# Pool-engine ordering around the per-batch clearing of the layer-1 max rows, in a two-layer cross-attention kernel with hand-placed semaphores

A Trainium2 kernel in raw Bass, reviewed for correctness before it was run.

## The reference

~~~python
import numpy as np
import jax
import jax.numpy as jnp
def _softmax(x, axis=-1):
    return jax.nn.softmax(x, axis=axis)
def _gelu(x):
    return jax.nn.gelu(x, approximate=True)
def _silu(x):
    return jax.nn.silu(x)
def _sigmoid(x):
    return jax.nn.sigmoid(x)
def _layernorm(x, axis=-1, eps=1e-05):
    m = jnp.mean(x, axis=axis, keepdims=True)
    v = jnp.var(x, axis=axis, keepdims=True)
    return (x - m) / jnp.sqrt(v + eps)
def _scatter_add(tgt, idx, src, axis=0):
    return tgt.at[idx].add(src)
def _segment_sum(src, seg, n):
    return jax.ops.segment_sum(src, seg, n)
kernel_name = 'mk_xattn_seq_d2_seqx_r8_13e8ea'
def setup_inputs(seed: int=0):
    np.random.seed(seed)
    _w = jnp.asarray
    def _rec_inputs():
        import jax
        import jax.numpy as jnp
        _rk = jax.random.key(seed)
        x = 7.22e-05 + 1 * jax.random.normal(jax.random.fold_in(_rk, 1), (4, 256, 256), jnp.float32)
        _lenS = 256 - jax.random.randint(jax.random.fold_in(_rk, 7), (4,), 0, max(1, 256 // 4) + 1, jnp.int32)
        _lenS2 = 512 - jax.random.randint(jax.random.fold_in(_rk, 8), (4,), 0, max(1, 512 // 4) + 1, jnp.int32)
        _ctx_2048P = jax.random.normal(jax.random.fold_in(_rk, 11), (4, 16, 256), jnp.float32)
        _ctx_2048c = jax.random.dirichlet(jax.random.fold_in(_rk, 511), 0.3 * jnp.ones((16,), jnp.float32), (4, 512))
        _ctx_2048t = jnp.einsum('bsk,bkd->bsd', _ctx_2048c, _ctx_2048P)
        _ctx_2048t = _ctx_2048t * jax.lax.rsqrt(jnp.mean(jnp.square(_ctx_2048t)) + 1e-12) * 0.953939
        ctx_2048 = 4.13588e-05 + 0.999923 * (_ctx_2048t + 0.3 * jax.random.normal(jax.random.fold_in(_rk, 611), (4, 512, 256), jnp.float32))
        _validS = jnp.arange(256)[None, :] < _lenS[:, None]
        _validS2 = jnp.arange(512)[None, :] < _lenS2[:, None]
        _causal = jnp.tril(jnp.ones((256, 256), dtype=bool))
        mask_Bx1xSxS2_ff0 = jnp.where(jnp.ones((4, 1, 256, 512), dtype=bool), 0.0, -1000000000.0).astype(jnp.float32)
        mask_BxS2_bf1 = jnp.ones((4, 512), dtype=bool)
        return (x, ctx_2048, mask_Bx1xSxS2_ff0, mask_BxS2_bf1)
    x, ctx_2048, mask_Bx1xSxS2_ff0, mask_BxS2_bf1 = _rec_inputs()
    def _L0_xattn_setup():
        import jax, jax.numpy as jnp
        import numpy as np
        H = 256
        NH = 32
        KVH = 8
        HD = H // NH
        GROUPS = NH // KVH
        EPS = 1e-06
        B, L, S = (4, 128, 128)
        def _gqa_forward(hidden_state, encoder_hidden_state, encoder_attention_mask, Wq, bq, Wk, bk, Wv, bv, Wo, bo, gamma, beta):
            b, l, _ = hidden_state.shape
            s = encoder_hidden_state.shape[1]
            q = hidden_state @ Wq + bq
            k = encoder_hidden_state @ Wk + bk
            v = encoder_hidden_state @ Wv + bv
            q = q.reshape(b, l, KVH, GROUPS, HD).transpose(0, 2, 3, 1, 4)
            k = k.reshape(b, s, KVH, HD).transpose(0, 2, 1, 3)
            v = v.reshape(b, s, KVH, HD).transpose(0, 2, 1, 3)
            scale = 1.0 / jnp.sqrt(jnp.asarray(HD, q.dtype))
            scores = jnp.einsum('bkgld,bksd->bkgls', q, k) * scale
            scores = scores + encoder_attention_mask[:, :, None, :, :]
            attn = jax.nn.softmax(scores, axis=-1)
            out = jnp.einsum('bkgls,bksd->bkgld', attn, v)
            out = out.transpose(0, 3, 1, 2, 4).reshape(b, l, H)
            out = out @ Wo + bo
            x = out + hidden_state
            mu = jnp.mean(x, axis=-1, keepdims=True)
            var = jnp.var(x, axis=-1, keepdims=True)
            return (x - mu) * jax.lax.rsqrt(var + EPS) * gamma + beta
        key = jax.random.key(seed)
        ks = jax.random.split(key, 12)
        sd = 0.02
        return {'hidden_state': jax.random.normal(ks[0], (B, L, H), jnp.float32), 'encoder_hidden_state': jax.random.normal(ks[1], (B, S, H), jnp.float32), 'encoder_attention_mask': jnp.zeros((B, 1, L, S), jnp.float32), 'Wq': jax.random.normal(ks[2], (H, H), jnp.float32) * sd, 'bq': jnp.zeros((H,), jnp.float32), 'Wk': jax.random.normal(ks[3], (H, KVH * HD), jnp.float32) * sd, 'bk': jnp.zeros((KVH * HD,), jnp.float32), 'Wv': jax.random.normal(ks[4], (H, KVH * HD), jnp.float32) * sd, 'bv': jnp.zeros((KVH * HD,), jnp.float32), 'Wo': jax.random.normal(ks[5], (H, H), jnp.float32) * sd, 'bo': jnp.zeros((H,), jnp.float32), 'gamma': jnp.ones((H,), jnp.float32), 'beta': jnp.zeros((H,), jnp.float32)}
    _L0_xattn_all = _L0_xattn_setup()
    _L0_xattn_in = {k: v for k, v in _L0_xattn_all.items() if k in ('Wq', 'bq', 'Wk', 'bk', 'Wv', 'bv', 'Wo', 'bo', 'gamma', 'beta')}
    del _L0_xattn_all
    def _L1_xattn_setup():
        import jax, jax.numpy as jnp
        import numpy as np
        D = 256
        H = 16
        HD = D // H
        INNER = 4 * D
        EPS = 1e-05
        def layer_norm(x, w, b):
            mu = jnp.mean(x, axis=-1, keepdims=True)
            var = jnp.mean(jnp.square(x - mu), axis=-1, keepdims=True)
            return (x - mu) * jax.lax.rsqrt(var + EPS) * w + b
        key = jax.random.key(seed)
        ks = jax.random.split(key, 12)
        B, LQ, LK = (4, 128, 256)
        std = 0.02
        inp = {'hidden_states': jax.random.normal(ks[0], (B, LQ, D), jnp.float32), 'encoder_hidden_states': jax.random.normal(ks[1], (B, LK, D), jnp.float32), 'encoder_attention_mask': jnp.ones((B, LK), dtype=bool), 'ln1_w': jnp.ones((D,), jnp.float32), 'ln1_b': jnp.zeros((D,), jnp.float32), 'q_w': jax.random.normal(ks[2], (D, D), jnp.float32) * std, 'q_b': jnp.zeros((D,), jnp.float32), 'k_w': jax.random.normal(ks[3], (D, D), jnp.float32) * std, 'k_b': jnp.zeros((D,), jnp.float32), 'v_w': jax.random.normal(ks[4], (D, D), jnp.float32) * std, 'v_b': jnp.zeros((D,), jnp.float32), 'cproj_w': jax.random.normal(ks[5], (D, D), jnp.float32) * std, 'cproj_b': jnp.zeros((D,), jnp.float32), 'ln2_w': jnp.ones((D,), jnp.float32), 'ln2_b': jnp.zeros((D,), jnp.float32), 'fc_w': jax.random.normal(ks[6], (D, INNER), jnp.float32) * std, 'fc_b': jnp.zeros((INNER,), jnp.float32), 'proj_w': jax.random.normal(ks[7], (INNER, D), jnp.float32) * std, 'proj_b': jnp.zeros((D,), jnp.float32)}
        return inp
    _L1_xattn_all = _L1_xattn_setup()
    _L1_xattn_in = {k: v for k, v in _L1_xattn_all.items() if k in ('ln1_w', 'ln1_b', 'q_w', 'q_b', 'k_w', 'k_b', 'v_w', 'v_b', 'cproj_w', 'cproj_b', 'ln2_w', 'ln2_b', 'fc_w', 'fc_b', 'proj_w', 'proj_b')}
    del _L1_xattn_all
    return {'x': x, 'ctx_2048': ctx_2048, 'mask_Bx1xSxS2_ff0': mask_Bx1xSxS2_ff0, 'mask_BxS2_bf1': mask_BxS2_bf1, 'L0_xattn_Wq': _L0_xattn_in['Wq'], 'L0_xattn_bq': _L0_xattn_in['bq'], 'L0_xattn_Wk': _L0_xattn_in['Wk'], 'L0_xattn_bk': _L0_xattn_in['bk'], 'L0_xattn_Wv': _L0_xattn_in['Wv'], 'L0_xattn_bv': _L0_xattn_in['bv'], 'L0_xattn_Wo': _L0_xattn_in['Wo'], 'L0_xattn_bo': _L0_xattn_in['bo'], 'L0_xattn_gamma': _L0_xattn_in['gamma'], 'L0_xattn_beta': _L0_xattn_in['beta'], 'L1_xattn_ln1_w': _L1_xattn_in['ln1_w'], 'L1_xattn_ln1_b': _L1_xattn_in['ln1_b'], 'L1_xattn_q_w': _L1_xattn_in['q_w'], 'L1_xattn_q_b': _L1_xattn_in['q_b'], 'L1_xattn_k_w': _L1_xattn_in['k_w'], 'L1_xattn_k_b': _L1_xattn_in['k_b'], 'L1_xattn_v_w': _L1_xattn_in['v_w'], 'L1_xattn_v_b': _L1_xattn_in['v_b'], 'L1_xattn_cproj_w': _L1_xattn_in['cproj_w'], 'L1_xattn_cproj_b': _L1_xattn_in['cproj_b'], 'L1_xattn_ln2_w': _L1_xattn_in['ln2_w'], 'L1_xattn_ln2_b': _L1_xattn_in['ln2_b'], 'L1_xattn_fc_w': _L1_xattn_in['fc_w'], 'L1_xattn_fc_b': _L1_xattn_in['fc_b'], 'L1_xattn_proj_w': _L1_xattn_in['proj_w'], 'L1_xattn_proj_b': _L1_xattn_in['proj_b']}
def reference(x, ctx_2048, mask_Bx1xSxS2_ff0, mask_BxS2_bf1, L0_xattn_Wq, L0_xattn_bq, L0_xattn_Wk, L0_xattn_bk, L0_xattn_Wv, L0_xattn_bv, L0_xattn_Wo, L0_xattn_bo, L0_xattn_gamma, L0_xattn_beta, L1_xattn_ln1_w, L1_xattn_ln1_b, L1_xattn_q_w, L1_xattn_q_b, L1_xattn_k_w, L1_xattn_k_b, L1_xattn_v_w, L1_xattn_v_b, L1_xattn_cproj_w, L1_xattn_cproj_b, L1_xattn_ln2_w, L1_xattn_ln2_b, L1_xattn_fc_w, L1_xattn_fc_b, L1_xattn_proj_w, L1_xattn_proj_b):
    import jax
    import jax.numpy as jnp
    def _L0_xattn_ref(hidden_state, encoder_hidden_state, encoder_attention_mask, Wq, bq, Wk, bk, Wv, bv, Wo, bo, gamma, beta):
        import jax, jax.numpy as jnp
        import numpy as np
        H = 256
        NH = 32
        KVH = 8
        HD = H // NH
        GROUPS = NH // KVH
        EPS = 1e-06
        B, L, S = (4, 128, 128)
        def _gqa_forward(hidden_state, encoder_hidden_state, encoder_attention_mask, Wq, bq, Wk, bk, Wv, bv, Wo, bo, gamma, beta):
            b, l, _ = hidden_state.shape
            s = encoder_hidden_state.shape[1]
            q = hidden_state @ Wq + bq
            k = encoder_hidden_state @ Wk + bk
            v = encoder_hidden_state @ Wv + bv
            q = q.reshape(b, l, KVH, GROUPS, HD).transpose(0, 2, 3, 1, 4)
            k = k.reshape(b, s, KVH, HD).transpose(0, 2, 1, 3)
            v = v.reshape(b, s, KVH, HD).transpose(0, 2, 1, 3)
            scale = 1.0 / jnp.sqrt(jnp.asarray(HD, q.dtype))
            scores = jnp.einsum('bkgld,bksd->bkgls', q, k) * scale
            scores = scores + encoder_attention_mask[:, :, None, :, :]
            attn = jax.nn.softmax(scores, axis=-1)
            out = jnp.einsum('bkgls,bksd->bkgld', attn, v)
            out = out.transpose(0, 3, 1, 2, 4).reshape(b, l, H)
            out = out @ Wo + bo
            x = out + hidden_state
            mu = jnp.mean(x, axis=-1, keepdims=True)
            var = jnp.var(x, axis=-1, keepdims=True)
            return (x - mu) * jax.lax.rsqrt(var + EPS) * gamma + beta
        return _gqa_forward(hidden_state, encoder_hidden_state, encoder_attention_mask, Wq, bq, Wk, bk, Wv, bv, Wo, bo, gamma, beta)
    def _L1_xattn_ref(hidden_states, encoder_hidden_states, encoder_attention_mask, ln1_w, ln1_b, q_w, q_b, k_w, k_b, v_w, v_b, cproj_w, cproj_b, ln2_w, ln2_b, fc_w, fc_b, proj_w, proj_b):
        import jax, jax.numpy as jnp
        import numpy as np
        D = 256
        H = 16
        HD = D // H
        INNER = 4 * D
        EPS = 1e-05
        def layer_norm(x, w, b):
            mu = jnp.mean(x, axis=-1, keepdims=True)
            var = jnp.mean(jnp.square(x - mu), axis=-1, keepdims=True)
            return (x - mu) * jax.lax.rsqrt(var + EPS) * w + b
        B, LQ, _ = hidden_states.shape
        LK = encoder_hidden_states.shape[1]
        residual = hidden_states
        x = layer_norm(hidden_states, ln1_w, ln1_b)
        q = (x @ q_w + q_b).reshape(B, LQ, H, HD).transpose(0, 2, 1, 3)
        k = (encoder_hidden_states @ k_w + k_b).reshape(B, LK, H, HD).transpose(0, 2, 1, 3)
        v = (encoder_hidden_states @ v_w + v_b).reshape(B, LK, H, HD).transpose(0, 2, 1, 3)
        scale = 1.0 / np.sqrt(HD).astype(np.float32)
        scores = jnp.einsum('bhqd,bhkd->bhqk', q, k) * scale
        mask = encoder_attention_mask[:, None, None, :]
        mask_value = jnp.finfo(scores.dtype).min
        scores = jnp.where(mask, scores, mask_value)
        attn = jax.nn.softmax(scores, axis=-1)
        out = jnp.einsum('bhqk,bhkd->bhqd', attn, v)
        out = out.transpose(0, 2, 1, 3).reshape(B, LQ, D)
        out = out @ cproj_w + cproj_b
        hidden = out + residual
        residual = hidden
        y = layer_norm(hidden, ln2_w, ln2_b)
        y = jax.nn.gelu(y @ fc_w + fc_b, approximate=True)
        y = y @ proj_w + proj_b
        return residual + y
    x = _L0_xattn_ref(x, ctx_2048, mask_Bx1xSxS2_ff0, L0_xattn_Wq, L0_xattn_bq, L0_xattn_Wk, L0_xattn_bk, L0_xattn_Wv, L0_xattn_bv, L0_xattn_Wo, L0_xattn_bo, L0_xattn_gamma, L0_xattn_beta)
    x = _L1_xattn_ref(x, ctx_2048, mask_BxS2_bf1, L1_xattn_ln1_w, L1_xattn_ln1_b, L1_xattn_q_w, L1_xattn_q_b, L1_xattn_k_w, L1_xattn_k_b, L1_xattn_v_w, L1_xattn_v_b, L1_xattn_cproj_w, L1_xattn_cproj_b, L1_xattn_ln2_w, L1_xattn_ln2_b, L1_xattn_fc_w, L1_xattn_fc_b, L1_xattn_proj_w, L1_xattn_proj_b)
    return x
_drawn_inputs = setup_inputs
def setup_inputs(seed=0):
    import zlib
    import numpy as np
    out = dict(_drawn_inputs(seed))
    spreads = {'L0_xattn_bq': (0.0, 0.8),
     'L0_xattn_bk': (0.0, 0.8),
     'L0_xattn_bv': (0.0, 0.1),
     'L0_xattn_bo': (0.0, 0.1),
     'L0_xattn_gamma': (1.0, 0.2),
     'L0_xattn_beta': (0.0, 0.1),
     'L1_xattn_ln1_w': (1.0, 0.6),
     'L1_xattn_ln1_b': (0.0, 0.8),
     'L1_xattn_q_b': (0.0, 0.8),
     'L1_xattn_k_b': (0.0, 0.8),
     'L1_xattn_v_b': (0.0, 0.277),
     'L1_xattn_cproj_b': (0.0, 0.1),
     'L1_xattn_ln2_w': (1.0, 0.6),
     'L1_xattn_ln2_b': (0.0, 0.8),
     'L1_xattn_fc_b': (0.0, 0.1),
     'L1_xattn_proj_b': (0.0, 0.1)}
    factors = {'L0_xattn_Wq': 8.0, 'L0_xattn_Wk': 8.0, 'L1_xattn_q_w': 8.0, 'L1_xattn_k_w': 8.0}
    for name, (base, spread) in spreads.items():
        noise = np.random.default_rng([zlib.crc32(name.encode()), seed]).standard_normal(out[name].shape)
        drawn = base * np.exp(spread * noise) if base else spread * noise
        out[name] = jnp.asarray(drawn.astype(out[name].dtype))
    for name, factor in factors.items():
        out[name] = (out[name] * factor).astype(out[name].dtype)
    return out
~~~

## The kernel before

This version failed with a data race:

~~~text
RaceCondition: Serialization hazard (Pool instruction with Q7 core 6 writing SBUF partitions 96-111 then Pool instruction with Q7 core 0 writing SBUF partitions 96-111): the earlier instruction is Pool instruction #35 and engine Pool is only synchronized with Pool instructions through #34 when the current instruction issues; two Q7 cores both reading, or both writing, the same 16 SBUF partitions at the same time can corrupt data and hang the Pool engine (seen on trn2 hardware). Make the Pool engine wait for the earlier instruction's completion before it issues the current one.
Earlier instruction:
I-477 :  PL TensorTensor wait:S[pool_step]>=6 out=[dt.bfloat16@parts_set+2560:[[3072, 128], [1, 256]]] in=[dt.float32@pres_set+512:[[1024, 128], [1, 256]], dt.bfloat16@parts_set+2048:[[3072, 128], [1, 256]]] op=AluOpType.subtract  update:S[parts_ready]++1
Current instruction:
I-478 :  PL Memset out=[dt.bfloat16@qs1_set+393216:[[4096, 3], [1, 4096]]] mode=Const constant=0  update:S[max_rows_cleared]++1
~~~

~~~python
from contextlib import ExitStack
import numpy as np
import concourse.bass as bass
from concourse import mybir
ALU = mybir.AluOpType
ACT = mybir.ActivationFunctionType
AX = mybir.AxisListType
F32 = mybir.dt.float32
BF16 = mybir.dt.bfloat16
I32 = mybir.dt.int32
U8 = mybir.dt.uint8
B, LQ, LK, D = 4, 256, 512, 256
P = 128
QT, KT, C = LQ // P, LK // P, D // P
INNER = 4 * D
FT = INNER // P
HD = (8, 16)
NH = (32, 16)
NG = (8, 16)
KF = tuple(g * d for g, d in zip(NG, HD))
UH = 8
NU = tuple(h // UH for h in NH)
UNITS = sum(NU)
STEPS = 4
BANKS = 4
LAG = 6
VW = 32
Q_PART = (0, 0, 0, 1, 1, 2)
K_PART = (0, 1, 2, 0, 1, 0)
PAIRS = len(Q_PART)
PROD = tuple(PAIRS * d for d in HD)
M_ROW = PROD
MASK_ROW = 99
S_ROWS = (PROD[0], MASK_ROW + 1)
ST_ROWS = tuple(m + 3 for m in M_ROW)
SCALE = tuple(float(d) ** -0.5 for d in HD)
FAR = float(2.0 ** 127)
EPS = (1e-6, 1e-5, 1e-5)
COL = {}
for _n, _w in (("bq0", C), ("bk0", 1), ("bv0", C), ("bq1", C), ("bk1", C), ("bv1", C), ("ln1w", C), ("ln1b", C),
               ("ln2w", C), ("ln2b", C), ("fcb", FT)):
    COL[_n] = (sum(w for _, w in COL.values()), _w)
NCOL = sum(w for _, w in COL.values())
ROW = {n: i for i, n in enumerate(("bo", "gamma", "beta", "cb", "pb"))}
def build(nc, xT, x, ctxT, mask, keymask, keymaskT, Wq0, Wk0, Wv, Wo0, Wq1, Wk1, Wc1, fcw, pjw, cols, rows, eye, out):
    with ExitStack() as ctx:
        def sb(name, shape, dt=F32):
            return ctx.enter_context(nc.sbuf_tensor(name, shape, dt))
        def sem(name):
            return ctx.enter_context(nc.semaphore(name))
        wq0 = sb("wq0", [P, C, D])
        wk0 = sb("wk0", [P, C, KF[0]])
        wv = sb("wv", [P, C, KF[0] + KF[1]])
        wo0 = sb("wo0", [P, C, D])
        wq1 = sb("wq1", [P, C, D])
        wk1 = sb("wk1", [P, C, D])
        wc1 = sb("wc1", [P, C, D])
        wfc = sb("wfc", [P, C, INNER])
        wpj = sb("wpj", [P, FT, D])
        col = sb("col", [P, NCOL])
        row = sb("row", [P, len(ROW), D])
        ident = sb("ident", [P, P])
        identb = sb("identb", [P, P], BF16)
        colq = sb("colq", [P, 2, C])
        bvb = sb("bvb", [P, 2, C, P])
        c0 = sb("c0", [P, 2, D])
        halfm = sb("halfm", [P, QT])
        mkp = sb("mkp", [P, 3, B * QT, LK], BF16)
        mabs = sb("mabs", [P, 1])
        flag = sb("flag", [1, 1])
        kmrow8 = sb("kmrow8", [1, B * LK], U8)
        kmrow = sb("kmrow", [1, B, LK], BF16)
        kmcol8 = sb("kmcol8", [P, B * KT], U8)
        kmcol = sb("kmcol", [P, B * KT])
        cxT = sb("cxT", [P, C, LK])
        xTs = sb("xTs", [P, C, LQ])
        xs = sb("xs", [P, QT, D])
        xr = sb("xr", [P, QT, D])
        pf = sb("pf", [P, 2, LK])
        pres = sb("pres", [P, 2, LK])
        parts = sb("parts", [P, 2, 3, LK], BF16)
        ks = (sb("ks0", [P, NG[0], LK], BF16), sb("ks1", [P, NG[1], LK], BF16))
        qs = (sb("qs0", [P, NH[0], LQ], BF16), sb("qs1", [P, NH[1], LQ], BF16))
        vs = (sb("vs0", [P, KT, NG[0], VW]), sb("vs1", [P, KT, NG[1], VW]))
        mx = sb("mx", [P, 2, 2 * UH])
        mres = sb("mres", [2 * UH, 2, P])
        mparts = sb("mparts", [2 * UH, 2, 3, P], BF16)
        pt = sb("pt", [P, 3, BANKS, LK])
        mk = pt[:].rearrange("p s j k -> p (s j) k")[:, 0:B * QT, :]
        oT = sb("oT", [P, 2, LK])
        rec = sb("rec", [P, 2, 2, QT, 4])
        att = sb("att", [P, QT, D])
        fT = sb("fT", [P, C, LQ])
        h0 = sb("h0", [P, QT, D])
        z = sb("z", [P, QT, D])
        x1 = sb("x1", [P, QT, D])
        x1r = sb("x1r", [P, QT, D])
        h1 = h0
        h1r = x1r
        st6 = sb("st6", [P, QT, 6])
        mv = sb("mv", [P, 3, QT, 2])
        ve = sb("ve", [P, 3, QT])
        rstd = sb("rstd", [P, 3, QT])
        g = sb("g", [P, FT, LQ])
        y = sb("y", [P, QT, D])
        sc = [ctx.enter_context(nc.psum_tensor(f"sc{i}", [P, LK], F32)) for i in range(2)]
        stb = [ctx.enter_context(nc.psum_tensor(f"st{i}", [P, LK], F32)) for i in range(3)]
        outp = ctx.enter_context(nc.psum_tensor("outp", [P, LK], F32))
        misc = [ctx.enter_context(nc.psum_tensor(f"misc{i}", [P, LK], F32)) for i in range(2)]
        kd = tuple(nc.dram_tensor(f"kd{l}", [B, PROD[l], NG[l], LK], BF16).ap() for l in range(2))
        qd = tuple(nc.dram_tensor(f"qd{l}", [B, PROD[l], NH[l], LQ], BF16).ap() for l in range(2))
        W_COUNT = (4, 2, 3, 3)
        s_w = [sem(f"weights_in{i}") for i in range(4)]
        s_mask = sem("mask_in")
        s_km = sem("keymask_in")
        s_pinit = sem("pool_setup_step")
        s_kmr = sem("keymask_row_ready")
        s_const = sem("consts_ready")
        s_c0p = sem("c0_product")
        s_fl = sem("flag_steps")
        s_mks = sem("mask_split_steps")
        s_mkp = sem("mask_parts")
        s_ctx = sem("ctx_in")
        s_xT = sem("xT_in")
        s_x = sem("x_in")
        s_xr = sem("xr_ready")
        s_mf = [sem(f"misc_full{i}") for i in range(2)]
        s_me = [sem(f"misc_free{i}") for i in range(2)]
        s_pt = sem("parts_ready")
        s_pool = sem("pool_step")
        s_dve = sem("dve_step")
        s_wr = [sem(f"stack_written{i}") for i in range(2)]
        s_ks = [sem(f"keys_in{l}") for l in range(2)]
        s_qs = [sem(f"queries_in{l}") for l in range(2)]
        s_qz = sem("max_rows_cleared")
        s_sf = sem("scores_full")
        s_sr = sem("scores_reduced")
        s_tf = sem("shifted_full")
        s_ex = sem("exp_done")
        s_pv = sem("pv_done")
        s_oe = sem("out_evacuated")
        s_mp = sem("max_parts_ready")
        s_mi = [sem(f"max_in{i}") for i in range(2)]
        s_mv = sem("moments_ready")
        s_rs = sem("rstd_ready")
        s_z = sem("normed_ready")
        s_x1 = sem("x1_ready")
        s_x1r = sem("x1r_ready")
        s_h1r = sem("h1r_ready")
        s_out = sem("out_written")
        order = (["k0", "q0"] + [f"v{t}" for t in range(KT)] + ["k1_0", "k1_1"]
                 + ["m0_0", "m0_1", "o0_0", "m0_2", "o0_1", "m0_3", "o0_2", "o0_3"] + ["a0", "w0", "y1", "q1"]
                 + ["m1_0", "m1_1", "o1_0", "o1_1"] + ["a1", "w1", "y2"] + [f"f{i}" for i in range(FT // 2)] + ["pj"])
        place = {n: (i % 2, i // 2) for i, n in enumerate(order)}
        assert len(order) % 2 == 0
        PER = len(order) // 2
        def full(eng, b, n):
            bank, i = place[n]
            eng.wait_ge(s_mf[bank], b * PER + i + 2)
            return misc[bank]
        def take(eng, b, n):
            bank, i = place[n]
            eng.wait_ge(s_me[bank], b * PER + i + 1)
            return misc[bank]
        def filled(ins, n):
            ins.then_inc(s_mf[place[n][0]], 1)
        def freed(ins, n):
            return ins.then_inc(s_me[place[n][0]], 1)
        def emptied(eng, b, *names):
            for n in names:
                bank, i = place[n]
                eng.wait_ge(s_me[bank], b * PER + i + 2)
        class Chain:
            def __init__(self, s, per_batch, before=0):
                self.s, self.n, self.k, self.at = s, per_batch, 0, before
            def start(self, b):
                self.b, self.k = b, 0
            def link(self, eng, ins):
                ins.then_inc(self.s, 1)
                self.k += 1
                eng.wait_ge(self.s, self.b * self.n + self.k + self.at)
            def end(self):
                assert self.k == self.n, (self.k, self.n)
        PARTS = ["k0", "q0_0", "q0_1", "k1_0", "k1_1", "q1_0", "q1_1"]
        NP = len(PARTS)
        FROM = ["k0", "q0", "q0", "k1_0", "k1_1", "q1", "q1"]
        WR = PAIRS * 16
        IN_SLOT = [(NP + 1) // 2, NP // 2]
        def rows_of(n):
            l = int(n[1])
            return KF[0] if n == "k0" else P
        def unit_no(layer, b, u):
            return b * UNITS + (NU[0] if layer else 0) + u
        def m_uses(layer, b, u):
            return b * (UNITS // 2) + (NU[0] // 2 if layer else 0) + u // 2
        def c1(n, c=0, rows=P):
            k = COL[n][0] + c
            return col[0:rows, k:k + 1]
        def await_(eng, s, value):
            if value > 0:
                eng.wait_ge(s, value)
        block = ctx.enter_context(nc.Block())
        @block.sync
        def _(sp):
            def load_ctx(b):
                sp.dma_start(cxT[:], ctxT[bass.ds(b, 1)].rearrange("o (c p) k -> p (o c) k", p=P)).then_inc(s_ctx, 16)
            def load_xT(b):
                sp.dma_start(xTs[:], xT[bass.ds(b, 1)].rearrange("o (c p) q -> p (o c) q", p=P)).then_inc(s_xT, 16)
            def load_x(b):
                sp.dma_start(xs[:], x[bass.ds(b, 1)].rearrange("o (t p) d -> p (o t) d", p=P)).then_inc(s_x, 16)
            load_ctx(0)
            load_xT(0)
            sp.dma_start(mk, mask.rearrange("b (t p) k -> p (b t) k", p=P)).then_inc(s_mask, 16)
            load_x(0)
            def write(b, i, dst, part_of, h, nh, d, n):
                sp.wait_ge(s_pt, b * NP + i + 1)
                for k in range(PAIRS):
                    to = dst[bass.ds(b, 1), k * d:(k + 1) * d, h:h + nh, :].rearrange("o d h t -> (o h) d t")
                    sp.dma_start(to, parts[0:nh * d, i % 2, part_of[k], 0:n]).then_inc(s_wr[i % 2], 16)
            def written(b, i):
                for s in range(2):
                    n = (i - s) // 2 + 1
                    sp.wait_ge(s_wr[s], (b * IN_SLOT[s] + n) * WR)
            def read(b, tile, src, l, s):
                sp.dma_start(tile[0:PROD[l]], src[bass.ds(b, 1)].rearrange("o r h t -> (o r) h t")).then_inc(s, 16)
            def max_rows(layer, b, u):
                sp.wait_ge(s_mp, unit_no(layer, b, u) + 1)
                for i in range(3):
                    r = M_ROW[layer] + i
                    sp.dma_start(qs[layer][r:r + 1, u * UH:(u + 1) * UH, :],
                                 mparts[:, u % 2, i, :]).then_inc(s_mi[u % 2], 16)
            for b in range(B):
                write(b, 0, kd[0], K_PART, 0, NG[0], HD[0], LK)
                write(b, 1, qd[0], Q_PART, 0, 16, HD[0], LQ)
                write(b, 2, qd[0], Q_PART, 16, 16, HD[0], LQ)
                written(b, 2)
                read(b, ks[0], kd[0], 0, s_ks[0])
                read(b, qs[0], qd[0], 0, s_qs[0])
                write(b, 3, kd[1], K_PART, 0, 8, HD[1], LK)
                write(b, 4, kd[1], K_PART, 8, 8, HD[1], LK)
                written(b, 4)
                read(b, ks[1], kd[1], 1, s_ks[1])
                sp.wait_ge(s_kmr, 1)
                sp.dma_start(ks[1][MASK_ROW:MASK_ROW + 1, :, :],
                             kmrow[0:1, bass.ds(b, 1), :].to_broadcast([1, NG[1], LK])).then_inc(s_ks[1], 16)
                if b < B - 1:
                    full(sp, b, "k1_1")
                    nb = b + 1
                    load_ctx(nb)
                    load_xT(nb)
                    sp.wait_ge(s_xr, b + 1)
                    load_x(nb)
                for u in range(NU[0]):
                    max_rows(0, b, u)
                write(b, 5, qd[1], Q_PART, 0, 8, HD[1], LQ)
                write(b, 6, qd[1], Q_PART, 8, 8, HD[1], LQ)
                written(b, 6)
                read(b, qs[1], qd[1], 1, s_qs[1])
                for u in range(NU[1]):
                    max_rows(1, b, u)
                emptied(sp, b, "pj")
                sp.dma_start(out[bass.ds(b, 1)].rearrange("o (t p) d -> p (o t) d", p=P), y[:]).then_inc(s_out, 16)
            sp.wait_ge(s_out, 16 * B)
        @block.gpsimd
        def _(pool):
            chain = Chain(s_pool, NP * 3 + 3)
            setup = Chain(s_pinit, 0)
            setup.start(0)
            setup.link(pool, pool.memset(vs[0][:], 0.0))
            setup.link(pool, pool.memset(vs[1][:], 0.0))
            setup.link(pool, pool.memset(halfm[:], -0.5))
            for l in range(2):
                setup.link(pool, pool.memset(vs[l][:, :, :, HD[l]:HD[l] + 1], 1.0))
            setup.link(pool, pool.memset(ks[0][32:64], 1.0))
            setup.link(pool, pool.memset(ks[1][96:MASK_ROW + 1], 1.0))
            setup.link(pool, pool.memset(qs[1][96:MASK_ROW + 1], 1.0))
            pool.wait_ge(s_km, 32)
            setup.link(pool, pool.tensor_scalar(kmcol[:], kmcol8[:], FAR, -FAR, ALU.mult, ALU.add))
            pool.tensor_scalar(kmrow[:].rearrange("o b k -> o (b k)"), kmrow8[:], FAR, -FAR, ALU.mult,
                               ALU.add).then_inc(s_kmr, 1)
            pool.wait_ge(s_kmr, 1)
            pool.wait_ge(s_w[0], 16 * W_COUNT[0])
            pool.tensor_copy(identb[:], ident[:])
            for l, n in enumerate(("bq0", "bq1")):
                k = COL[n][0]
                pool.tensor_scalar(colq[:, l, :], col[:, k:k + C], SCALE[l], None, ALU.mult)
            for l, n in enumerate(("bv0", "bv1")):
                for c in range(C):
                    last = pool.tensor_copy(bvb[:, l, c, :], c1(n, c).to_broadcast([P, P]))
            last.then_inc(s_const, 1)
            def split(b, i, n):
                s, r = i % 2, rows_of(PARTS[i])
                emptied(pool, b, FROM[i])
                await_(pool, s_wr[s], (b * IN_SLOT[s] + i // 2) * WR)
                a, left, p3 = pf[0:r, s, 0:n], pres[0:r, s, 0:n], parts[0:r, s, :, 0:n]
                chain.link(pool, pool.tensor_copy(p3[:, 0], a))
                chain.link(pool, pool.tensor_tensor(left, a, p3[:, 0], ALU.subtract))
                chain.link(pool, pool.tensor_copy(p3[:, 1], left))
                pool.tensor_tensor(p3[:, 2], left, p3[:, 1], ALU.subtract).then_inc(s_pt, 1)
            def inv_std(b, i):
                pool.wait_ge(s_mv, 3 * b + i + 1)
                chain.link(pool, pool.tensor_scalar(ve[:, i, :], mv[:, i, :, 1], EPS[i], None, ALU.add))
                pool.tensor_tensor(rstd[:, i, :], ve[:, i, :], halfm[:], ALU.pow).then_inc(s_rs, 1)
            def split_mask():
                pool.wait_ge(s_mask, 16)
                pool.wait_ge(s_fl, 1)
                pool.tensor_scalar(mk, mk, -FAR, FAR, ALU.max, ALU.min).then_inc(s_mks, 1)
                pool.wait_ge(s_mks, 1)
                pool.tensor_copy(mkp[:, 0], mk).then_inc(s_mks, 1)
                pool.wait_ge(s_mks, 2)
                pool.tensor_tensor(mk, mk, mkp[:, 0], ALU.subtract).then_inc(s_mks, 1)
                pool.wait_ge(s_mks, 3)
                pool.tensor_copy(mkp[:, 1], mk).then_inc(s_mks, 1)
                pool.wait_ge(s_mks, 4)
                pool.tensor_tensor(mkp[:, 2], mk, mkp[:, 1], ALU.subtract).then_inc(s_mkp, 1)
            split_mask()
            for b in range(B):
                chain.start(b)
                split(b, 0, LK)
                split(b, 1, LQ)
                await_(pool, s_pv, b * UNITS * STEPS)
                pool.memset(qs[1][96:MASK_ROW], 0.0).then_inc(s_qz, 1)
                split(b, 2, LQ)
                split(b, 3, LK)
                split(b, 4, LK)
                pool.wait_ge(s_x, 16 * b + 16)
                pool.wait_ge(s_me[0], 1)
                pool.tensor_tensor(xr[:], xs[:], c0[:, 0:1, :].to_broadcast([P, QT, D]), ALU.add).then_inc(s_xr, 1)
                inv_std(b, 0)
                inv_std(b, 1)
                pool.wait_ge(s_x1, b + 1)
                pool.tensor_tensor(x1r[:], x1[:], c0[:, 1:2, :].to_broadcast([P, QT, D]), ALU.add).then_inc(s_x1r, 1)
                split(b, 5, LQ)
                split(b, 6, LQ)
                inv_std(b, 2)
                emptied(pool, b, "w1")
                pool.tensor_tensor(h1r[:], h1[:], row[:, ROW["pb"]:ROW["pb"] + 1, :].to_broadcast([P, QT, D]),
                                   ALU.add).then_inc(s_h1r, 1)
                chain.end()
        @block.vector
        def _(dve):
            chain = Chain(s_dve, UNITS * 3 + 3 + 2)
            dve.wait_ge(s_mask, 16)
            dve.tensor_reduce(mabs[:], mk, AX.XY, ALU.max, apply_absolute_value=True).then_inc(s_fl, 1)
            dve.wait_ge(s_mf[1], 1)
            dve.tensor_reduce(flag[:], misc[1][0:1, 0:P], AX.X, ALU.max).then_inc(s_me[1], 1)
            dve.wait_ge(s_mf[0], 1)
            for l, n in enumerate(("bo", "cb")):
                last = dve.tensor_tensor(c0[:, l, :], misc[0][:, l * D:(l + 1) * D], row[:, ROW[n], :], ALU.add)
            last.then_inc(s_me[0], 1)
            def values(b, t):
                m = full(dve, b, f"v{t}")
                if t == 0:
                    await_(dve, s_pv, b * UNITS * STEPS)
                dve.tensor_copy(vs[0][:, t, :, 0:HD[0]], m[:, 0:KF[0]].rearrange("p (g d) -> p g d", d=HD[0]))
                ins = dve.tensor_copy(vs[1][:, t, :, 0:HD[1]],
                                      m[:, KF[0]:KF[0] + KF[1]].rearrange("p (g d) -> p g d", d=HD[1]))
                freed(ins, f"v{t}")
            def maxima(layer, b, u, q):
                n0 = unit_no(layer, b, u) * STEPS * BANKS + q * BANKS
                for i in range(BANKS):
                    dve.wait_ge(s_sf, n0 + i + 1)
                    k = q * BANKS + i
                    dve.tensor_reduce(mx[:, u % 2, k:k + 1], sc[i % 2][:], AX.X, ALU.max,
                                      negate=True).then_inc(s_sr, 1)
            def split_maxima(layer, b, u):
                m = full(dve, b, f"m{layer}_{u}")[0:2 * UH, 0:P]
                s = u % 2
                await_(dve, s_mi[s], m_uses(layer, b, u) * 48)
                chain.link(dve, dve.tensor_copy(mparts[:, s, 0, :], m))
                ins = dve.tensor_tensor(mres[:, s, :], m, mparts[:, s, 0, :], ALU.subtract)
                freed(ins, f"m{layer}_{u}")
                emptied(dve, b, f"m{layer}_{u}")
                chain.link(dve, dve.tensor_copy(mparts[:, s, 1, :], mres[:, s, :]))
                dve.tensor_tensor(mparts[:, s, 2, :], mres[:, s, :], mparts[:, s, 1, :],
                                  ALU.subtract).then_inc(s_mp, 1)
            def normalise(layer, b, u):
                d = HD[layer]
                m = full(dve, b, f"o{layer}_{u}")
                v = m[:].rearrange("p (h t j w) -> p h t j w", h=2, t=QT, w=VW)
                r = rec[:, u % 2]
                chain.link(dve, dve.reciprocal(r.rearrange("p h t j -> p (h t) j"),
                                               m[:].rearrange("p (a j w) -> p a j w", a=2 * QT, w=VW)[:, :, :, d]))
                a = att[:, :, u * UH * d:(u + 1) * UH * d].rearrange("p t (j h d) -> p h t j d", h=2, d=d)
                for h in range(2):
                    ins = dve.tensor_tensor(a[:, h], v[:, h, :, :, 0:d],
                                            r[:, h].unsqueeze(3).to_broadcast([P, QT, 4, d]), ALU.mult)
                freed(ins, f"o{layer}_{u}")
            def moments(b, i, src):
                for t in range(QT):
                    ins = dve.bn_stats(st6[:, t, :], src[:, t, :])
                chain.link(dve, ins)
                for t in range(QT):
                    ins = dve.bn_aggr(mv[:, i, t, :], st6[:, t, :])
                ins.then_inc(s_mv, 1)
            def centre(b, i, src):
                dve.wait_ge(s_rs, 3 * b + i + 1)
                for t in range(QT):
                    ins = dve.tensor_scalar(z[:, t, :], src[:, t, :], mv[:, i, t, 0:1], rstd[:, i, t:t + 1],
                                            ALU.subtract, ALU.mult)
                return ins
            def attention(layer, b):
                nu = NU[layer]
                for t in range(nu * STEPS + LAG + 3):
                    if t < nu * STEPS:
                        maxima(layer, b, t // STEPS, t % STEPS)
                    if t % STEPS == 0 and 0 < t <= nu * STEPS:
                        split_maxima(layer, b, t // STEPS - 1)
                    v = t - LAG - 2
                    if v >= 0 and v % STEPS == 0 and v // STEPS >= 1:
                        normalise(layer, b, v // STEPS - 1)
            def rowb(n):
                return row[:, ROW[n]:ROW[n] + 1, :].to_broadcast([P, QT, D])
            for b in range(B):
                chain.start(b)
                for t in range(KT):
                    values(b, t)
                attention(0, b)
                m = full(dve, b, "w0")
                dve.wait_ge(s_xr, b + 1)
                ins = dve.tensor_tensor(h0[:].rearrange("p t d -> p (t d)"), m[:], xr[:].rearrange("p t d -> p (t d)"), ALU.add)
                freed(ins, "w0")
                emptied(dve, b, "w0")
                moments(b, 0, h0)
                chain.link(dve, centre(b, 0, h0))
                chain.link(dve, dve.tensor_tensor(h0[:], z[:], rowb("gamma"), ALU.mult))
                await_(dve, s_x1r, b)
                dve.tensor_tensor(x1[:], h0[:], rowb("beta"), ALU.add).then_inc(s_x1, 1)
                dve.wait_ge(s_x1, b + 1)
                moments(b, 1, x1)
                centre(b, 1, x1).then_inc(s_z, 1)
                attention(1, b)
                m = full(dve, b, "w1")
                dve.wait_ge(s_x1r, b + 1)
                await_(dve, s_h1r, b)
                ins = dve.tensor_tensor(h1[:].rearrange("p t d -> p (t d)"), m[:], x1r[:].rearrange("p t d -> p (t d)"), ALU.add)
                freed(ins, "w1")
                emptied(dve, b, "w1")
                moments(b, 2, h1)
                centre(b, 2, h1).then_inc(s_z, 1)
                m = full(dve, b, "pj")
                dve.wait_ge(s_h1r, b + 1)
                await_(dve, s_out, 16 * b)
                ins = dve.tensor_tensor(y[:].rearrange("p t d -> p (t d)"), m[:], h1r[:].rearrange("p t d -> p (t d)"), ALU.add)
                freed(ins, "pj")
                chain.end()
        @block.scalar
        def _(act):
            def load(i, tile, src):
                act.dma_start(tile[:], src).then_inc(s_w[i], 16)
            load(0, col, cols)
            load(0, wk0, Wk0.rearrange("(c p) n -> p c n", p=P))
            load(0, wq0, Wq0.rearrange("(c p) n -> p c n", p=P))
            load(0, ident, eye)
            load(1, wv, Wv.rearrange("(c p) n -> p c n", p=P))
            load(1, wk1, Wk1.rearrange("(c p) n -> p c n", p=P))
            act.dma_start(kmcol8[:], keymaskT).then_inc(s_km, 16)
            act.dma_start(kmrow8[:], keymask).then_inc(s_km, 16)
            load(2, wo0, Wo0.rearrange("(c p) n -> p c n", p=P))
            load(2, wc1, Wc1.rearrange("(c p) n -> p c n", p=P))
            load(2, row, rows.to_broadcast([P, len(ROW), D]))
            load(3, wq1, Wq1.rearrange("(c p) n -> p c n", p=P))
            load(3, wfc, fcw.rearrange("(c p) n -> p c n", p=P))
            load(3, wpj, pjw.rearrange("(c p) n -> p c n", p=P))
            def project(b, i, n, psum, rows, width, bias, scale=1.0):
                await_(act, s_pt, b * NP + max(i - 1, 0))
                ins = act.activation(pf[0:rows, i % 2, 0:width], psum, ACT.Identity, bias=bias, scale=scale)
                return ins
            def exps(layer, b, u, kt):
                n0 = unit_no(layer, b, u) * STEPS * BANKS + kt * BANKS
                step = unit_no(layer, b, u) * STEPS + kt
                local = ((NU[0] if layer else 0) + u) * STEPS + kt
                for j in range(BANKS):
                    act.wait_ge(s_tf, n0 + j + 1)
                    if j == 0:
                        await_(act, s_pv, step - 2)
                    bank = (local * BANKS + j) % 3
                    bias = kmcol[:, bass.ds(b * KT + kt, 1)] if layer else 0.0
                    act.activation(pt[:, local % 3, j, :], stb[bank][:], ACT.Exp, bias=bias).then_inc(s_ex, 1)
            def evacuate(layer, b, u):
                U = unit_no(layer, b, u)
                act.wait_ge(s_pv, U * STEPS + STEPS)
                act.copy(oT[:, u % 2, :], outp[:]).then_inc(s_oe, 1)
            def attention(layer, b):
                nu = NU[layer]
                for s in range(nu * STEPS + 2):
                    if s < nu * STEPS:
                        exps(layer, b, s // STEPS, s % STEPS)
                    if s % STEPS == 1 and s > STEPS:
                        evacuate(layer, b, s // STEPS - 1)
            act.wait_ge(s_const, 1)
            for b in range(B):
                m = full(act, b, "k0")
                freed(project(b, 0, "k0", m[0:KF[0], 0:LK], KF[0], LK, c1("bk0", rows=KF[0])), "k0")
                m = full(act, b, "q0")
                for c in range(C):
                    ins = project(b, 1 + c, "q0", m[:, c * LQ:(c + 1) * LQ], P, LQ, colq[:, 0, c:c + 1], SCALE[0])
                freed(ins, "q0")
                for c in range(C):
                    m = full(act, b, f"k1_{c}")
                    freed(project(b, 3 + c, "k1", m[:, 0:LK], P, LK, c1("bk1", c)), f"k1_{c}")
                attention(0, b)
                m = full(act, b, "a0")
                freed(act.copy(fT[:].rearrange("p c q -> p (c q)"), m[:]), "a0")
                m = full(act, b, "y1")
                for c in range(C):
                    ins = act.activation(fT[:, c, :], m[:, c * LQ:(c + 1) * LQ], ACT.Identity, bias=c1("ln1b", c),
                                         scale=c1("ln1w", c))
                freed(ins, "y1")
                m = full(act, b, "q1")
                for c in range(C):
                    ins = project(b, 5 + c, "q1", m[:, c * LQ:(c + 1) * LQ], P, LQ, colq[:, 1, c:c + 1], SCALE[1])
                freed(ins, "q1")
                attention(1, b)
                m = full(act, b, "a1")
                freed(act.copy(fT[:].rearrange("p c q -> p (c q)"), m[:]), "a1")
                m = full(act, b, "y2")
                for c in range(C):
                    ins = act.activation(fT[:, c, :], m[:, c * LQ:(c + 1) * LQ], ACT.Identity, bias=c1("ln2b", c),
                                         scale=c1("ln2w", c))
                freed(ins, "y2")
                for i in range(FT // 2):
                    m = full(act, b, f"f{i}")
                    for k in range(2):
                        ins = act.activation(g[:, 2 * i + k, :], m[:, k * LQ:(k + 1) * LQ], ACT.Gelu_apprx_tanh,
                                             bias=c1("fcb", 2 * i + k))
                    freed(ins, f"f{i}")
        @block.tensor
        def _(pe):
            pe.wait_ge(s_w[0], 16 * W_COUNT[0])
            pe.wait_ge(s_fl, 1)
            pe.transpose(misc[1][0:1, 0:P], mabs[:], ident[:]).then_inc(s_mf[1], 1)
            pe.wait_ge(s_const, 1)
            pe.wait_ge(s_w[2], 16 * W_COUNT[2])
            for l, w in enumerate((wo0, wc1)):
                for c in range(C):
                    ins = pe.matmul(misc[0][:, l * D:(l + 1) * D], bvb[:, l, c, :], w[:, c, :], start=c == 0, stop=c == C - 1)
            ins.then_inc(s_mf[0], 1)
            pe.wait_ge(s_me[1], 1)
            masked = pe.value_load(flag[0:1, 0:1].bitcast(I32))
            def product(out_, pairs):
                for i, (l, r) in enumerate(pairs):
                    ins = pe.matmul(out_, l, r, start=i == 0, stop=i == len(pairs) - 1)
                return ins
            def scores(layer, b, u, q, add_mask):
                n0 = unit_no(layer, b, u) * STEPS * BANKS + q * BANKS
                R = S_ROWS[layer]
                if q == 0 and u == 0:
                    pe.wait_ge(s_ks[layer], 16 * (1 + layer) * (b + 1))
                    pe.wait_ge(s_qs[layer], 16 * (b + 1))
                    if layer:
                        pe.wait_ge(s_qz, b + 1)
                for i in range(BANKS):
                    k = q * BANKS + i
                    h, t = u * UH + k // QT, k % QT
                    await_(pe, s_sr, n0 + i - 1)
                    more = add_mask and layer == 0
                    ins = pe.matmul(sc[i % 2][:], qs[layer][0:R, h, t * P:(t + 1) * P],
                                    ks[layer][0:R, h * NG[layer] // NH[layer], :], start=True, stop=not more)
                    if more:
                        for p in range(3):
                            ins = pe.matmul(sc[i % 2][:], identb[:], mkp[:, p, bass.ds(b * QT + t, 1), :],
                                            start=False, stop=p == 2)
                    ins.then_inc(s_sf, 1)
            def shifted(layer, b, u, kt, add_mask):
                U = unit_no(layer, b, u)
                local = ((NU[0] if layer else 0) + u) * STEPS + kt
                R = ST_ROWS[layer]
                if kt == 0:
                    pe.wait_ge(s_mi[u % 2], (m_uses(layer, b, u) + 1) * 48)
                for j in range(BANKS):
                    n = U * STEPS * BANKS + kt * BANKS + j
                    ln = local * BANKS + j
                    h = u * UH + 2 * j
                    bank = stb[ln % 3]
                    await_(pe, s_ex, n - 2)
                    more = add_mask and layer == 0
                    ins = pe.matmul(bank[:], ks[layer][0:R, h * NG[layer] // NH[layer], kt * P:(kt + 1) * P],
                                    qs[layer][0:R, h:h + 2, :], start=True, stop=not more)
                    if more:
                        o = bank[:].rearrange("p (h t q) -> p h t q", h=2, q=P)
                        for p in range(3):
                            for t in range(QT):
                                ins = pe.matmul(o[:, :, t, :], mkp[:, p, bass.ds(b * QT + t, 1), kt * P:(kt + 1) * P],
                                                identb[:].unsqueeze(1).to_broadcast([P, 2, P]),
                                                start=False, stop=p == 2)
                    ins.then_inc(s_tf, 1)
            def values(layer, b, u, kt):
                U = unit_no(layer, b, u)
                local = ((NU[0] if layer else 0) + u) * STEPS + kt
                if kt == 0:
                    await_(pe, s_oe, U)
                    if u == 0 and layer == 0:
                        emptied(pe, b, *(f"v{t}" for t in range(KT)))
                pe.wait_ge(s_ex, (U * STEPS + kt + 1) * BANKS)
                for j in range(BANKS):
                    if layer == 0:
                        gs = (u * UH + 2 * j) * NG[0] // NH[0]
                        ins = pe.matmul(outp[VW * j:VW * (j + 1), :], vs[0][:, kt, gs, :], pt[:, local % 3, j, :],
                                        start=kt == 0, stop=kt == KT - 1)
                    else:
                        for i in range(2):
                            ins = pe.matmul(outp[VW * j:VW * (j + 1), i * LQ:(i + 1) * LQ],
                                            vs[1][:, kt, u * UH + 2 * j + i, :],
                                            pt[:, local % 3, j, i * LQ:(i + 1) * LQ],
                                            start=kt == 0 and i == 0, stop=kt == KT - 1, skip_group_check=True)
                ins.then_inc(s_pv, 1)
            def turn_maxima(layer, b, u):
                n = f"m{layer}_{u}"
                m = take(pe, b, n)
                pe.wait_ge(s_sr, (unit_no(layer, b, u) + 1) * STEPS * BANKS)
                filled(pe.transpose(m[0:2 * UH, 0:P], mx[:, u % 2, :], ident[:]), n)
            def turn_out(layer, b, u):
                n = f"o{layer}_{u}"
                m = take(pe, b, n)
                pe.wait_ge(s_oe, unit_no(layer, b, u) + 1)
                for i in range(2 * QT):
                    ins = pe.transpose(m[:, i * P:(i + 1) * P], oT[:, u % 2, i * P:(i + 1) * P], ident[:])
                filled(ins, n)
            def attention(layer, b, add_mask):
                nu = NU[layer]
                for t in range(nu * STEPS + LAG + 3):
                    if t < nu * STEPS:
                        scores(layer, b, t // STEPS, t % STEPS, add_mask)
                    s = t - LAG
                    if 0 <= s < nu * STEPS:
                        shifted(layer, b, s // STEPS, s % STEPS, add_mask)
                    if t % STEPS == 0 and 0 < t <= nu * STEPS:
                        turn_maxima(layer, b, t // STEPS - 1)
                    v = s - 1
                    if 0 <= v < nu * STEPS:
                        values(layer, b, v // STEPS, v % STEPS)
                    w = s - 2
                    if w > 0 and w % STEPS == 0:
                        turn_out(layer, b, w // STEPS - 1)
            def turn(b, n, src):
                m = take(pe, b, n)
                for c in range(C):
                    for t in range(QT):
                        ins = pe.transpose(m[:, c * LQ + t * P:c * LQ + (t + 1) * P], src[:, t, c * P:(c + 1) * P], ident[:])
                filled(ins, n)
            def to_model(b, n, w):
                m = take(pe, b, n)
                for t in range(QT):
                    ins = product(m[:, t * D:(t + 1) * D], [(fT[:, c, t * P:(t + 1) * P], w[:, c, :]) for c in range(C)])
                filled(ins, n)
            def queries(b, n, w, src):
                m = take(pe, b, n)
                for o in range(C):
                    ins = product(m[:, o * LQ:(o + 1) * LQ], [(w[:, c, o * P:(o + 1) * P], src[:, c, :]) for c in range(C)])
                filled(ins, n)
            def batches(add_mask):
                for b in range(B):
                    pe.wait_ge(s_ctx, 16 * (b + 1))
                    m = take(pe, b, "k0")
                    filled(product(m[0:KF[0], :], [(wk0[:, c, :], cxT[:, c, :]) for c in range(C)]), "k0")
                    pe.wait_ge(s_xT, 16 * (b + 1))
                    queries(b, "q0", wq0, xTs)
                    for t in range(KT):
                        m = take(pe, b, f"v{t}")
                        filled(product(m[:, 0:KF[0] + KF[1]], [(cxT[:, c, t * P:(t + 1) * P], wv[:, c, :]) for c in range(C)]), f"v{t}")
                    for o in range(C):
                        m = take(pe, b, f"k1_{o}")
                        filled(product(m[:], [(wk1[:, c, o * P:(o + 1) * P], cxT[:, c, :]) for c in range(C)]), f"k1_{o}")
                    attention(0, b, add_mask)
                    emptied(pe, b, *(f"o0_{u}" for u in range(NU[0])))
                    turn(b, "a0", att)
                    emptied(pe, b, "a0")
                    to_model(b, "w0", wo0)
                    pe.wait_ge(s_z, 2 * b + 1)
                    turn(b, "y1", z)
                    emptied(pe, b, "y1")
                    queries(b, "q1", wq1, fT)
                    attention(1, b, add_mask)
                    emptied(pe, b, *(f"o1_{u}" for u in range(NU[1])))
                    turn(b, "a1", att)
                    emptied(pe, b, "a1")
                    to_model(b, "w1", wc1)
                    pe.wait_ge(s_z, 2 * b + 2)
                    turn(b, "y2", z)
                    emptied(pe, b, "y2")
                    for i in range(FT // 2):
                        m = take(pe, b, f"f{i}")
                        for k in range(2):
                            o = 2 * i + k
                            ins = product(m[:, k * LQ:(k + 1) * LQ], [(wfc[:, c, o * P:(o + 1) * P], fT[:, c, :]) for c in range(C)])
                        filled(ins, f"f{i}")
                    m = take(pe, b, "pj")
                    emptied(pe, b, *(f"f{i}" for i in range(FT // 2)))
                    for t in range(QT):
                        ins = product(m[:, t * D:(t + 1) * D], [(g[:, f, t * P:(t + 1) * P], wpj[:, f, :]) for f in range(FT)])
                    filled(ins, "pj")
            pe.wait_ge(s_w[1], 16 * W_COUNT[1])
            pe.wait_ge(s_w[3], 16 * W_COUNT[3])
            pe.wait_ge(s_mkp, 1)
            with pe.If(masked != 0):
                batches(True)
            with pe.Else():
                batches(False)
def kernel(**inputs):
    import concourse.bacc as _bacc
    from concourse.bass_utils import run_bass_kernel_spmd as _run
    a = {n: np.asarray(v) for n, v in inputs.items()}
    l0 = {n[len("L0_xattn_"):]: v for n, v in a.items() if n.startswith("L0_xattn_")}
    l1 = {n[len("L1_xattn_"):]: v for n, v in a.items() if n.startswith("L1_xattn_")}
    def columns(v):
        return v.reshape(-1, P).T
    bv0 = np.repeat(l0["bv"].reshape(NG[0], 1, HD[0]), NH[0] // NG[0], axis=1).reshape(D)
    bk0 = np.concatenate([l0["bk"], np.zeros(P - KF[0], np.float32)])
    vectors = {"bq0": l0["bq"], "bk0": bk0, "bv0": bv0, "bq1": l1["q_b"], "bk1": l1["k_b"], "bv1": l1["v_b"],
               "ln1w": l1["ln1_w"], "ln1b": l1["ln1_b"], "ln2w": l1["ln2_w"], "ln2b": l1["ln2_b"], "fcb": l1["fc_b"]}
    broad = {"bo": l0["bo"], "gamma": l0["gamma"], "beta": l0["beta"], "cb": l1["cproj_b"], "pb": l1["proj_b"]}
    keymask = a["mask_BxS2_bf1"].view(np.uint8)
    arrays = {
        "xT": a["x"].transpose(0, 2, 1),
        "x": a["x"],
        "ctxT": a["ctx_2048"].transpose(0, 2, 1),
        "mask": a["mask_Bx1xSxS2_ff0"].reshape(B, LQ, LK),
        "keymask": keymask.reshape(1, B * LK),
        "keymaskT": keymask.reshape(B * KT, P).T,
        "Wq0": l0["Wq"], "Wk0": l0["Wk"], "Wv": np.concatenate([l0["Wv"], l1["v_w"]], axis=1), "Wo0": l0["Wo"],
        "Wq1": l1["q_w"], "Wk1": l1["k_w"], "Wc1": l1["cproj_w"], "fcw": l1["fc_w"], "pjw": l1["proj_w"],
        "cols": np.concatenate([columns(vectors[n]) for n in COL], axis=1),
        "rows": np.stack([broad[n] for n in ROW])[None],
        "eye": np.eye(P, dtype=np.float32),
    }
    arrays = {n: np.ascontiguousarray(v) for n, v in arrays.items()}
    nc = _bacc.Bacc("TRN2", target_bir_lowering=False, num_devices=1)
    args = [nc.dram_tensor(f"in_{n}", v.shape, mybir.dt.from_np(v.dtype), kind="ExternalInput").ap()
            for n, v in arrays.items()]
    out = nc.dram_tensor("out", (B, LQ, D), F32, kind="ExternalOutput").ap()
    build(nc, *args, out)
    r = _run(nc, [{f"in_{n}": v for n, v in arrays.items()}], core_ids=[0])
    return r.results[0]["out"]
~~~

## The change

The kernel computes two cross-attention layers and an MLP for four batches. Keys and queries are split into three bf16 parts and stacked along the contraction dimension, and the negated row maxima enter as extra stacked rows. The change makes the Pool engine wait for its previous split before it zeroes `qs[1][96:MASK_ROW]`, and wait for that memset before the next split. This removes the overlap in which two Q7 cores write partitions 96-111. The arithmetic is meant to stay as it was.

~~~diff
--- before.py
+++ after.py
@@ -318,9 +318,11 @@
                 chain.start(b)
                 split(b, 0, LK)
                 split(b, 1, LQ)
                 await_(pool, s_pv, b * UNITS * STEPS)
+                pool.wait_ge(s_pt, b * NP + 2)
                 pool.memset(qs[1][96:MASK_ROW], 0.0).then_inc(s_qz, 1)
+                pool.wait_ge(s_qz, b + 1)
                 split(b, 2, LQ)
                 split(b, 3, LK)
                 split(b, 4, LK)
                 pool.wait_ge(s_x, 16 * b + 16)
~~~

## The check

The check is the build for the chip, then a run in the instruction-level simulator with its race detector on. The run must end, and the outputs must be finite and agree with the reference within bounds. The ways it can end:

A. it passes
B. a data race: two accesses to the same memory (SBUF, PSUM or DRAM) that nothing orders, a PSUM bank conflict among them
C. a semaphore race: a wait that different increments can meet, or an increment or clear that is not ordered with a wait and can change what the wait sees
D. deadlock or hang: instructions wait on each other for ever, whether the build finds the cycle, the simulator stops, or the run times out
E. NaN or inf turns up in an output or on the way
F. wrong values: finite, but they differ from the reference by more than the check allows
G. a read of memory that was never written or still holds another tile's data, or an access out of bounds
H. the build refuses the kernel: no space, an operand or instruction that the hardware rules do not allow, or a check of the builder such as low-precision accumulation
I. the chip stops the program with an error

## The review, before the run

**The changed lines.** `s_pt` gets one increment per `split`, and NP is 7. After `split(b, 1)` it stands at 7b+2, which is exactly what `pool.wait_ge(s_pt, b * NP + 2)` asks for. `s_qz` gets one increment per batch, so `b + 1` is right. Pool produces both increments itself before each wait, so neither wait can hang. The memset starts at partition 96 and therefore runs on core 0; it is now fenced on both sides. Every other Pool instruction in the batch loop starts at partition 0. The setup memsets at 32 and 96 each go through `setup.link`. This closes the reported hazard.

**Counts checked.**
- Pool chain: 7·3+3 = 24 links. DVE chain: 6·3+3+2 = 23. Both match their constructors.
- `misc`: 32 names, 16 per bank. PE issues m0_2 before o0_0, but they sit on different banks, so each bank's order holds. The +1/+2 offsets cover the one setup use of each bank.
- `s_wr`: 96 per write, slots {4, 3} per batch. `written(b, 2/4/6)` waits for the exact totals, so the DRAM reads follow the writes.
- `s_mi`: 48 per use, three uses per slot per batch. `mparts` is not overwritten while its DMAs are in flight.
- `stb` rotates over 3 (96 uses per batch) and `pt` over 3 (24 steps per batch). Both divide evenly, and `s_ex >= n-2` and `s_pv >= step-2` fit.
- `outp`: `s_oe >= U` guards reuse. In layer 1 only `i == 0` starts, so the second half finds cleared bits and overwrites, as the Trainium skill's PSUM page allows.

**Reuse checked.** Reloads of `ks`, `qs` and `vs` follow `s_pv` of the previous batch. `z`, `h0`/`h1`, `x1r`/`h1r`, `att`, `fT`, `g` and `y` are each ordered through a `misc` wait or an explicit semaphore. `mk` aliases `pt`, but PE waits for `s_mkp` before any batch. Rows 48-50 and 96-99 are initialised before they are read. PE and ACT do not deadlock at unit boundaries: `evacuate(0)` needs values step 3, which PE issues before it blocks on `s_oe`.

**Least trusted place: `shifted` in layer 1.** It takes heads in pairs, `h = u * UH + 2 * j`, with moving operand `qs[layer][0:R, h:h+2, :]`. The single stationary operand is `ks[layer][0:R, h * NG[layer] // NH[layer], ...]`.

In layer 0 this is correct: NG/NH = 8/32, so h and h+1 share a key group. In layer 1, NG = NH = 16, so the index is just `h`. Queries of head 1 are multiplied by keys of head 0, those of head 3 by keys of head 2, and so on.

The reference is `einsum('bhqd,bhkd->bhqk')`, where every head has its own keys. `kd[1]` indeed stores 16 separate heads. `scores` visits each head with its own key, and `values` splits the pair with `for i in range(2)`. Only `shifted` omits that split, so all eight odd heads of layer 1 get wrong attention weights.

**Size of the effect.** The ones column renormalises, so results normally stay finite. With q and k weights scaled by 8, scores have a spread near 11 and the softmax is sharp. The odd heads therefore pick largely unrelated tokens. Value rows have spread about 0.32. Through 128 rows of `cproj_w` at 0.02, the error is roughly 0.08 on an output of size about 1, far above the rounding error the three-way split aims for.

The subtracted maximum comes from the correct keys, so the odd heads' exponents are not bounded by zero. Differences of tens are expected. Reaching 88, or an all-underflow row, is possible but unlikely, leaving a small chance of inf or NaN.

A race later in the batch would surface before the value comparison; none was found.

A 4%, B 5%, C 1%, D 2%, E 4%, F 81%, G 1%, H 1%, I 1%

Forecast: F

## The result

The version gave wrong values.

~~~text
output 0 (4, 256, 256): relative error 9.890e-02 (under 2e-2 is asked for); farthest at (3, 52, 147): -1.0716195106506348 for -1.6310217380523682
~~~

## The repair

A later version passed the same check. Against the failing version:

~~~diff
--- before.py
+++ after.py
@@ -577,8 +577,12 @@
                     bank = stb[ln % 3]
                     await_(pe, s_ex, n - 2)
                     more = add_mask and layer == 0
-                    ins = pe.matmul(bank[:], ks[layer][0:R, h * NG[layer] // NH[layer], kt * P:(kt + 1) * P],
-                                    qs[layer][0:R, h:h + 2, :], start=True, stop=not more)
+                    shared = NH[layer] // NG[layer] // 2 > 0
+                    for i in range(1 if shared else 2):
+                        hs = 2 if shared else 1
+                        ins = pe.matmul(bank[:, i * LQ:(i + hs) * LQ],
+                                        ks[layer][0:R, (h + i) * NG[layer] // NH[layer], kt * P:(kt + 1) * P],
+                                        qs[layer][0:R, h + i:h + i + hs, :], start=True, stop=not more)
                     if more:
                         o = bank[:].rearrange("p (h t q) -> p h t q", h=2, q=P)
                         for p in range(3):
~~~

## Why

**The fault.** It lies in `shifted`, in a matmul the change did not touch:

`ins = pe.matmul(bank[:], ks[layer][0:R, h * NG[layer] // NH[layer], kt * P:(kt + 1) * P],`
`qs[layer][0:R, h:h + 2, :], start=True, stop=not more)`

One instruction has one stationary operand, and every moving column is multiplied by it. Here the moving operand holds two heads, h and h+1, each 256 queries wide, and they fill the 512 columns of the bank. The stationary operand holds the keys of the single group `h * NG[layer] // NH[layer]`.

In layer 0 that is right. `NH` is 32 and `NG` is 8, so four consecutive heads share a group. `h = u * UH + 2 * j` is always even, so h and h+1 fall in the same group.

In layer 1 `NH` and `NG` are both 16, so the index is h itself. For h = 0, 2, ..., 14 the second half of the bank becomes the queries of head h+1 against the keys of head h. The reference has `einsum('bhqd,bhkd->bhqk', q, k)`, which gives each head its own keys.

**How it reaches the output.** `scores` visits one head at a time with its own keys, so the row maxima of layer 1 are right. `values` takes the second half with `vs[1][:, kt, u * UH + 2 * j + i, :]`, so the value head is right too. Only the weights are wrong.

The ones column written by `pool.memset(vs[l][:, :, :, HD[l]:HD[l] + 1], 1.0)` sums those same wrong exponentials, and `normalise` divides by that sum. An odd head therefore delivers a weighted mean of its own values with weights from its neighbour's keys. In this run the output was finite and plausible in size.

Eight of sixteen heads, 128 of the 256 columns of `att`, pass through `wc1` in this state. The run stops with a relative error of 9.890e-02 against 2e-2.

**Why it appeared only now.** The same matmul stands in the version before, whose run ended on the race report. The two new waits on Pool removed that report and exposed the values. They do not cause the mismatch, and they are still present in the version that passed.

**The repair.** `shared = NH[layer] // NG[layer] // 2 > 0` is true in layer 0 (32 // 8 // 2 = 2) and false in layer 1 (16 // 16 // 2 = 0). Layer 0 makes one trip with `hs = 2` and `i = 0`, which is the old instruction.

Layer 1 makes two trips, each 256 columns wide, with keys `(h + i) * NG[layer] // NH[layer]` and queries `h + i:h + i + hs`. Each half now meets its own head's keys, so this cures the cause.

Both trips carry `start=True` in one bank. That is safe because each half is complete after one matmul. By the Trainium skill's page "PSUM — Partial Sum Buffer", a starting matmul clears accumulate bits over the bank but leaves data it does not write.

`ins` is the second matmul, so `s_tf` still rises once per bank and no count changes. The mask branch below runs only in layer 0 and is unaffected.

**What is not settled.** No run compares single heads or `att`, so the split of the 9.890e-02 over heads is not measured. The shown difference to the passing version is this one hunk, which leaves little room for a second cause above the bound.

## On a chip

The fault would do the same harm on a chip: the instruction multiplies the queries of odd heads by the wrong keys, and the simulator raised no error for it. This rests on the code and on the Trainium skill's page "TensorE: Matmul & The Clock Gate", which states that a matmul computes `lhsT.T @ rhs`.

## The review in hindsight

The review was right in both letter and place. After closing the changed waits by count, it went on to a function outside the diff and put numbers into `h * NG[layer] // NH[layer]` for each layer. That gave shared groups at 8/32 and the plain head index at 16/16.

The deciding step was then to compare three functions that walk the same heads: "Only `shifted` omits that split". It also followed the wrong weights through the ones column to a finite result. That is why it chose F over E, while keeping a small chance for overflow because the maxima belong to the correct keys.

Its rough error, 0.08 on an output of size about 1, is close to the reported 9.890e-02. The two are not the same measure, so the agreement is only in order of magnitude.

## What to carry to other kernels

When a version stopped on a race is repaired, review the whole arithmetic again: the earlier run ended before any value was compared. Where one routine serves grouped-query and plain multi-head layers, put each layer's head and group counts into every index. Where a matmul packs several heads into its moving operand, check that its one stationary operand is the right one for each of them. Compare the routines that walk the same heads; one that pairs heads where its siblings split them deserves the first look.
